# A change to a kernel

A Trainium2 kernel in raw Bass. Each change is traced through the code before it is run; then its result is given, and at the end why.

## The inputs

From the reference program:

~~~python
kernel_name = 'mk_gnn_resnorm_d4_gnn_r16_31a147'
~~~

The reference program's inputs, by name, type and shape:

~~~text
x: float32 [6250, 64]
src: int32 [206250]
dst: int32 [206250]
edge_attr_64: float32 [206250, 64]
L0_gnn_W: float32 [64, 128]
L0_gnn_b: float32 [64]
L1_gnn_W0: float32 [64, 64]
L1_gnn_b0: float32 [64]
L1_gnn_gamma0: float32 [64]
L1_gnn_beta0: float32 [64]
L1_gnn_W1: float32 [64, 64]
L1_gnn_b1: float32 [64]
L1_gnn_gamma1: float32 [64]
L1_gnn_beta1: float32 [64]
L1_gnn_W2: float32 [64, 64]
L1_gnn_b2: float32 [64]
L1_gnn_gamma2: float32 [64]
L1_gnn_beta2: float32 [64]
L2_gnn_W1: float32 [32, 68]
L2_gnn_b1: float32 [32]
L2_gnn_W2: float32 [6, 32]
L2_gnn_b2: float32 [6]
L3_gnn_W1: float32 [64, 64]
L3_gnn_b1: float32 [64]
L3_gnn_W2: float32 [64, 64]
L3_gnn_b2: float32 [64]
~~~

## The kernel

This version passes the check below. Parts that the changes do not touch are left out, as marked.

~~~python
from contextlib import ExitStack
import concourse.bass as bass
from concourse import mybir
F32 = mybir.dt.float32
F16 = mybir.dt.float16
BF16 = mybir.dt.bfloat16
I32 = mybir.dt.int32
ALU = mybir.AluOpType
ACT = mybir.ActivationFunctionType
AX = mybir.AxisListType
P = 128
N = 6250
NE = 206250
D = 64
NT = 49
NP_ = NT * P
NB = 403
NC = NB * 4
WD = 8
WC = WD * NT
NW = NP_ // WD
WPT = P // WD
BPT = 8
RX = 4
QS = 4
NPASS = 10
NSLOT = 7
HALF = [(0, 25), (25, 49)]
EPS = 1e-5
def hold(eng, *pairs):
    vals = [(s, eng.snap(v)) for s, v in pairs]
    for s, v in vals:
        eng.wait_ge(s, v)
class Chain:
    def __init__(self, eng, sem):
        self.eng, self.sem, self.n = eng, sem, 0
    def op(self, ins):
        self.n += 1
        ins.then_inc(self.sem, 1)
        return (self.sem, self.n)
    def here(self):
        return (self.sem, self.n)
    def wait(self, *marks):
        for s, v in marks:
            self.eng.wait_ge(s, v)
def build(nc, I, out):
    with ExitStack() as G:
        def sb(ctx, name, shape, dt):
            return ctx.enter_context(nc.sbuf_tensor(name, shape, dt))
        def ps(ctx, name, shape, dt):
            return ctx.enter_context(nc.psum_tensor(name, shape, dt))
        def sem(name):
            return G.enter_context(nc.semaphore(name))
        a_fwd = nc.dram_tensor("a_fwd", (NT, P, NT * P), BF16).ap()
        a_bwd = nc.dram_tensor("a_bwd", (NT, P, NT, P), BF16).ap()
        d_win = nc.dram_tensor("d_win", (7, P, 2), I32).ap()
        d_blk = nc.dram_tensor("d_blk", (QS, P, 2), I32).ap()
        X = sb(G, "X", [P, NT, D], F32)
        S = sb(G, "S", [P, NT, D + 1], F32)
        ident = sb(G, "ident", [P, P], F32)
        identb = sb(G, "identb", [P, P], BF16)
        M = sb(G, "M", [P, P], F32)
        AB = ExitStack()
        Kn = sb(AB, "Kn", [P, NC + 8], F32)
        Ln = sb(AB, "Ln", [P, NC + 8], F32)
        dstp = sb(AB, "dstp", [P, NB, 4], F32)
        srci = sb(AB, "srci", [P, NB, 4], I32)
        tabw = sb(AB, "tabw", [1, 7 * P * 2], I32)
        tabb = sb(AB, "tabb", [1, QS * P * 2], I32)
        iotaw = sb(AB, "iotaw", [P, WC], F16)
        iotap = sb(AB, "iotap", [P, P], F32)
        iotah = sb(AB, "iotah", [P, P], F16)
        wtab = sb(AB, "wtab", [P, NW], F32)
        ttab = sb(AB, "ttab", [P, NT], F32)
# ... lines 75 to 78 left out
def prep(nc, I, sem, sb, ps, V):
    Kn, Ln, dstp, srci = V["Kn"], V["Ln"], V["dstp"], V["srci"]
    ident, identb, M, X, S = V["ident"], V["identb"], V["M"], V["X"], V["S"]
    iotaw, iotap, iotah, wtab, ttab = V["iotaw"], V["iotap"], V["iotah"], V["wtab"], V["ttab"]
    tabw, tabb, d_win, d_blk = V["tabw"], V["tabb"], V["d_win"], V["d_blk"]
    REG = [(P, slice(0, 3)), (NB - 3 * P, slice(3, 4))]
    with ExitStack() as C:
# ... lines 86 to 99 left out
        cxB = sb(C, "cxB", [P, NC], F32)
        cnB = sb(C, "cnB", [P, NC], F32)
        mk = sb(C, "mk", [P, NC], F32)
        m2 = sb(C, "m2", [P, NC], F32)
        up = sb(C, "up", [P, NC], F32)
        dn = sb(C, "dn", [P, NC], F32)
        it = sb(C, "it", [P, NC], I32)
        itw = sb(C, "itw", [P, NW], I32)
# ... lines 108 to 111 left out
        lo7 = sb(C, "lo7", [P, 7], F32)
        hi7 = sb(C, "hi7", [P, 7], F32)
        r1 = sb(C, "r1", [P, 7], F32)
        r0 = sb(C, "r0", [P, 7], F32)
        wi = sb(C, "wi", [P, 7, 2], I32)
        wj = sb(C, "wj", [P, 7, 2], I32)
        wf = sb(C, "wf", [P, 7, 2], F32)
        bank = [ps(C, f"pa{i}", [P, 512], F32) for i in range(4)]
        s_ld, s_gp, s_pe, s_v, s_a, s_tb, s_x = (sem(f"a_{n}") for n in ("ld", "gp", "pe", "v", "a", "tb", "x"))
        b = C.enter_context(nc.Block())
        V_EDGE, V_BLK, V_WIN = [], [], []
        @b.vector
        def _(e):
# ... lines 125 to 158 left out
            e.wait_ge(s_gp, 12)
            c.op(e.tensor_copy(wtab[:, :], itw[:, :]))
# ... lines 161 to 165 left out
            c.op(e.tensor_scalar(up[:, :], it[:, :], 1.0, None, ALU.add))
            c.op(e.tensor_scalar(dn[:, :], it[:, :], -1.0, float(NC), ALU.mult, ALU.add))
            c.wait(c.here())
            c.op(e.tensor_scalar(hi7[:, :], lo7[:, :], float(WD - 1), None, ALU.add))
            c.wait(c.here())
            e.wait_ge(s_a, 24)
            for g in range(7):
                c.op(e.tensor_scalar(m2[:, :], cnB[:, :], hi7[:, g:g + 1], None, ALU.is_le))
                c.wait(c.here())
                c.op(e.scalar_tensor_tensor(out=mk[:, :], in0=cxB[:, :], scalar=lo7[:, g:g + 1], in1=m2[:, :],
                                            op0=ALU.is_ge, op1=ALU.mult))
                c.wait(c.here())
                c.op(e.tensor_tensor(m2[:, :], mk[:, :], up[:, :], ALU.mult))
                c.wait(c.here())
                c.op(e.tensor_reduce(r1[:, g:g + 1], m2[:, :], AX.X, ALU.max))
                c.op(e.tensor_tensor(mk[:, :], mk[:, :], dn[:, :], ALU.mult))
                c.wait(c.here())
                c.op(e.tensor_reduce(r0[:, g:g + 1], mk[:, :], AX.X, ALU.max))
            c.wait(c.here())
            c.op(e.tensor_scalar(wf[:, :, 0], r0[:, :], -1.0, float(NC), ALU.mult, ALU.add))
            c.wait(c.here())
            c.op(e.tensor_tensor(wf[:, :, 1], r1[:, :], wf[:, :, 0], ALU.subtract))
            c.wait(c.here())
            c.op(e.tensor_scalar(wf[:, :, 1], wf[:, :, 1], 1.0, 3.0, ALU.max, ALU.add))
            c.wait(c.here())
            c.op(e.tensor_copy(wj[:, :, :], wf[:, :, :]))
            c.wait(c.here())
            c.op(e.tensor_copy(wi[:, :, 0], wj[:, :, 0]))
            c.op(e.tensor_scalar(wj[:, :, 1], wj[:, :, 1], -4, None, ALU.bitwise_and))
            c.wait(c.here())
            c.op(e.tensor_tensor(wi[:, :, 1], wf[:, :, 0], wj[:, :, 1], ALU.add))
            V_WIN.append(c.n)
            c.wait(c.here())
        @b.sync
        def _(e):
            for dst, src in ((si, I["src"]), (di, I["dst"])):
                e.dma_start(dst[:, 0:3, :], src[0:3 * P, :].rearrange("(q p) n -> p q n", p=P)).then_inc(s_ld, 16)
                e.dma_start(dst[0:NB - 3 * P, 3, :], src[3 * P:NB, :]).then_inc(s_ld, 16)
            e.dma_start(X[:, :, :], I["x"].rearrange("(t p) f -> p t f", p=P)).then_inc(s_x, 16)
            e.wait_ge(s_v, V_BLK[0])
            for q in range(QS):
                n = min(P, NB - q * P)
                e.dma_start(d_blk[q, 0:n, :], bi[0:n, q, :]).then_inc(s_tb, 16)
            e.wait_ge(s_v, V_WIN[0])
            e.dma_start(d_win.rearrange("g p k -> p g k"), wi[:, :, :]).then_inc(s_tb, 16)
            e.wait_ge(s_tb, 16 * (QS + 1))
            e.dma_start(tabw[:, :], d_win.rearrange("g p k -> (g p k)").rearrange("(a n) -> a n", a=1)).then_inc(s_tb, 16)
            e.dma_start(tabb[:, 0:2 * NB], d_blk.rearrange("q p k -> (q p k)")[0:2 * NB].rearrange("(a n) -> a n", a=1)).then_inc(s_tb, 16)
            e.wait_ge(s_tb, 16 * (QS + 3))
            e.wait_ge(s_x, 16)
        @b.gpsimd
        def _(e):
# ... lines 218 to 229 left out
            g.op(e.iota(it[:, :], pattern=[[1, NC]], base=0, channel_multiplier=0))
            g.op(e.iota(itw[:, :], pattern=[[WC, NW]], base=0, channel_multiplier=0))
# ... lines 232 to 238 left out
        def _(e):
            e.wait_ge(s_gp, 12)
# ... lines 241 to 278 left out
def edges(nc, I, sem, sb, ps, V):
    Kn, Ln, dstp, srci = V["Kn"], V["Ln"], V["dstp"], V["srci"]
    ident, identb, S = V["ident"], V["identb"], V["S"]
    iotaw, iotap, iotah, wtab, ttab = V["iotaw"], V["iotap"], V["iotah"], V["wtab"], V["ttab"]
    tabw, tabb, a_fwd, a_bwd = V["tabw"], V["tabb"], V["a_fwd"], V["a_bwd"]
    with ExitStack() as C:
        xg = [sb(C, f"xg{r}", [P, 4, D], F32) for r in range(RX)]
        eg = [sb(C, f"eg{r}", [P, 4 * D], F32) for r in range(RX)]
        msg = [sb(C, f"msg{r}", [P, 4, D + 1], F32) for r in range(2)]
        oh = [sb(C, f"oh{r}", [P, 4, P], F32) for r in range(2)]
        wk = [sb(C, f"wk{r}", [P, 4, WC], BF16) for r in range(2)]
        wl = [sb(C, f"wl{r}", [P, 4, P], BF16) for r in range(2)]
        stage = sb(C, "stage", [P, 2, NT, P], BF16)
        stgT = sb(C, "stgT", [P, NT, P], BF16)
        pw = [ps(C, f"pw{r}", [P, 512], F32) for r in range(2)]
        pm = [ps(C, f"pm{r}", [P, 512], F32) for r in range(2)]
        pt = [ps(C, f"pt{r}", [P, 1024], BF16) for r in range(2)]
        s_x = [sem(f"b_x{r}") for r in range(RX)]
        s_e = [sem(f"b_e{r}") for r in range(RX)]
        s_use, s_one = sem("b_use"), sem("b_one")
        s_oh, s_mm, s_sv = sem("b_oh"), sem("b_mm"), sem("b_sv")
        s_wo, s_wm, s_wv = sem("b_wo"), sem("b_wm"), sem("b_wv")
        s_tt, s_te = sem("b_tt"), sem("b_te")
        s_af, s_ab, s_free = sem("b_af"), sem("b_ab"), sem("b_free")
        def tiles(e, k):
            return (e.value_load(tabb[0:1, bass.ds(2 * k, 1)], min_val=0, max_val=NT - 1),
                    e.value_load(tabb[0:1, bass.ds(2 * k + 1, 1)], min_val=1, max_val=NT))
        def chunks(e, w):
            return (e.value_load(tabw[0:1, bass.ds(2 * w, 1)], min_val=0, max_val=NC),
                    e.value_load(tabw[0:1, bass.ds(2 * w + 1, 1)], min_val=4, max_val=NC + 4))
        b = C.enter_context(nc.Block())
        @b.sync
        def _(e):
            for k in range(NB):
                if k >= RX:
                    e.wait_ge(s_use, k - RX + 1)
                e.dma_start(eg[k % RX][:, :], I["e"][k]).then_inc(s_e[k % RX], 16)
                t = k // BPT - 1
                if t >= 0 and t < NT and k % BPT == 5:
                    e.wait_ge(s_wv, WPT * t + WPT + 2)
                    e.dma_start(a_fwd[t], stage[:, t % 2, :, :].rearrange("p s n -> p (s n)")).then_inc(s_af, 16)
                    e.wait_ge(s_te, 7 * t + 9)
                    e.dma_start(a_bwd[:, :, t, :].rearrange("s p l -> p s l"), stgT[:, :, :]).then_inc(s_ab, 16)
                if t >= 0 and t < NT and k % BPT == 7:
                    e.wait_ge(s_af, 16 * (t + 1))
                    e.wait_ge(s_ab, 16 * (t + 1))
                    e.sem_inc(s_free, 1)
        @b.gpsimd
        def _(e):
            for k in range(NB):
                if k >= RX:
                    e.wait_ge(s_use, k - RX + 1)
                for m in range(4):
                    e.indirect_dma_start(xg[k % RX][:, m, :], None, I["x"],
                                         bass.IndirectOffsetOnAxis(ap=srci[:, k, m:m + 1], axis=0)) \
                        .then_inc(s_x[k % RX], 16)
        @b.vector
        def _(e):
            for r in range(2):
                e.memset(msg[r][:, :, D:D + 1], 1.0).then_inc(s_one, 1)
            kk, kp, wv = (e.alloc_register(n) for n in ("v_kk", "v_kp", "v_wv"))
            wk_k, wk_p, wk_v = (e.alloc_register(n) for n in ("v_wk", "v_wp", "v_ww"))
            for r in (kk, kp, wk_k, wk_p):
                e.reg_mov(r, 0)
            def block(t, u):
                k = t * BPT + u
                r, h = u % RX, u % 2
                i = t * (BPT // RX) + u // RX + 1
                e.reg_add(wv, kp, 2)
                e.reg_mov(kp, kk)
                t0, t1 = tiles(e, k)
                hold(e, (s_x[r], 64 * i), (s_e[r], 16 * i), (s_mm, wv))
                e.tensor_tensor(msg[h][:, :, 0:D], xg[r][:, :, :], eg[r][:, :].rearrange("p (m f) -> p m f", m=4),
                                ALU.mult).then_inc(s_use, 1)
                with e.Fori(t0, t1) as j:
                    hold(e, (s_mm, wv))
                    for m in range(4):
                        ins = e.tensor_scalar(oh[h][:, m, :], iotap[:, :], ttab[:, bass.ds(j, 1)],
                                              dstp[:, bass.ds(k, 1), m], ALU.add, ALU.is_equal)
                    ins.then_inc(s_oh, 1)
                    e.reg_add(kk, kk, 1)
                    e.reg_add(wv, kk, 2)
            def window(t, u):
                w = t * WPT + u
                h = u % 2
                e.reg_add(wk_v, wk_p, 2)
                e.reg_mov(wk_p, wk_k)
                c0, c1 = chunks(e, w)
                with e.Fori(c0, c1, 4) as j:
                    hold(e, (s_wm, wk_v))
                    for m in range(4):
                        c = j + m
                        e.tensor_scalar(wl[h][:, m, :], iotah[:, :], Ln[:, bass.ds(c, 1)], None, ALU.is_equal)
                        ins = e.tensor_scalar(wk[h][:, m, :], iotaw[:, :], wtab[:, bass.ds(w, 1)],
                                              Kn[:, bass.ds(c, 1)], ALU.add, ALU.is_equal)
                    ins.then_inc(s_wo, 1)
                    e.reg_add(wk_k, wk_k, 1)
                    e.reg_add(wk_v, wk_k, 2)
            with e.Fori(0, NT) as t:
                for u in range(BPT):
                    block(t, u)
                    window(t, 2 * u)
                    window(t, 2 * u + 1)
            for u in range(NB - NT * BPT):
                block(NT + u // BPT, u % BPT)
        @b.tensor
        def _(e):
            e.wait_ge(s_one, 2)
            e.sem_inc(s_mm, 2)
            e.sem_inc(s_wm, 2)
            kk, wk_k = e.alloc_register("t_kk"), e.alloc_register("t_wk")
            e.reg_mov(kk, 1)
            e.reg_mov(wk_k, 1)
            def block(t, u):
                k = t * BPT + u
                h = u % 2
                t0, t1 = tiles(e, k)
                with e.Fori(t0, t1) as j:
                    hold(e, (s_sv, kk))
                    e.matmul(pm[h][:, 0:D + 1], ident[:, :], S[:, bass.ds(j, 1), :], start=True, stop=False)
                    hold(e, (s_oh, kk))
                    for m in range(4):
                        ins = e.matmul(pm[h][:, 0:D + 1], oh[h][:, m, :], msg[h][:, m, :], start=False, stop=(m == 3))
                    ins.then_inc(s_mm, 1)
                    e.reg_add(kk, kk, 1)
            def window(t, u):
                w = t * WPT + u
                h = u % 2
                c0, c1 = chunks(e, w)
                def trip(first):
                    if first:
                        hold(e, (s_wv, w + 1), (s_wo, wk_k))
                    else:
                        hold(e, (s_wo, wk_k))
                    for m in range(4):
                        ins = e.matmul(pw[h][:, 0:WC], wl[h][:, m, :], wk[h][:, m, :],
                                       start=first and m == 0, stop=(m == 3), skip_group_check=True)
                    ins.then_inc(s_wm, 1)
                    e.reg_add(wk_k, wk_k, 1)
                trip(True)
                with e.If(c0 + 4 < c1):
                    with e.Fori(c0 + 4, c1, 4):
                        trip(False)
            with e.Fori(0, NT) as t:
                for u in range(BPT):
                    block(t, u)
                    window(t, 2 * u)
                    window(t, 2 * u + 1)
                hold(e, (s_wv, WPT * t + WPT + 2))
                for g in range(7):
                    hold(e, (s_te, 7 * t + g + 1))
                    for m in range(7):
                        ins = e.transpose(pt[g % 2][:, m * P:(m + 1) * P], stage[:, bass.ds(t % 2, 1), 7 * g + m, :],
                                          identb[:, :])
                    ins.then_inc(s_tt, 1)
            for u in range(NB - NT * BPT):
                block(NT + u // BPT, u % BPT)
        @b.scalar
        def _(e):
            e.sem_inc(s_sv, 1)
            e.sem_inc(s_wv, 2)
            e.sem_inc(s_te, 2)
            e.sem_inc(s_free, 2)
            kk, wk_k = e.alloc_register("a_kk"), e.alloc_register("a_wk")
            e.reg_mov(kk, 3)
            e.reg_mov(wk_k, 2)
            def block(t, u):
                k = t * BPT + u
                t0, t1 = tiles(e, k)
                with e.Fori(t0, t1) as j:
                    hold(e, (s_mm, kk))
                    e.activation(S[:, bass.ds(j, 1), :], pm[u % 2][:, 0:D + 1], ACT.Copy).then_inc(s_sv, 1)
                    e.reg_add(kk, kk, 1)
            def window(t, u):
                w = t * WPT + u
                c0, c1 = chunks(e, w)
                with e.Fori(c0, c1, 4):
                    e.reg_add(wk_k, wk_k, 1)
                hold(e, (s_wm, wk_k))
                e.activation(stage[:, bass.ds(t % 2, 1), :, u * WD:(u + 1) * WD],
                             pw[u % 2][:, 0:WC].rearrange("p (d h) -> p h d", h=NT), ACT.Copy).then_inc(s_wv, 1)
            with e.Fori(0, NT) as t:
                hold(e, (s_free, t + 1))
                for u in range(BPT):
                    block(t, u)
                    window(t, 2 * u)
                    window(t, 2 * u + 1)
                hold(e, (s_free, t + 2))
                for g in range(7):
                    hold(e, (s_tt, 7 * t + g + 1))
                    e.activation(stgT[:, 7 * g:7 * g + 7, :], pt[g % 2][:, 0:7 * P].rearrange("p (a n) -> p a n", a=7),
                                 ACT.Copy).then_inc(s_te, 1)
            for u in range(NB - NT * BPT):
                block(NT + u // BPT, u % BPT)
class Lines:
# ... lines 474 to 482 left out
    def run(self, eng, e):
        for make, after, counted in self.q[eng]:
# ... lines 485 to 487 left out
            if counted:
                ins.then_inc(self.sems[eng], 1)
def layers(nc, I, out, sem, sb, ps, V):
    X, S, ident, M = V["X"], V["S"], V["ident"], V["M"]
    a_fwd, a_bwd = V["a_fwd"], V["a_bwd"].rearrange("s p a l -> s p (a l)")
    LAST = N - (NT - 1) * P
    with ExitStack() as C:
        Y = sb(C, "Y", [P, NT, D], F32)
        T = sb(C, "T", [P, NT, D], F32)
        U = sb(C, "U", [P, NT, D], F32)
        A = sb(C, "A", [P, NT, D], F32)
        R = sb(C, "R", [P, NT, D], F32)
        Z = sb(C, "Z", [P, NT, 3, D], BF16)
        slot = [sb(C, f"slot{r}", [P, 25 * P], BF16) for r in range(NSLOT)]
# ... lines 502 to 524 left out
        bank = [ps(C, f"pc{i}", [P, 512], F32) for i in range(8)]
        s_w, s_out = sem("c_w"), sem("c_out")
        s_a = [sem(f"c_a{r}") for r in range(NSLOT)]
        s_pm, s_pr, s_fr = sem("c_pm"), sem("c_pr"), sem("c_fr")
        L = Lines({k: sem("c_q" + k) for k in "vatg"})
# ... lines 530 to 559 left out
        wl = (s_w, 16 * len(loads))
        npass = [0]
        def aggregate(src, back, *after):
# ... lines 563 to 569 left out
            def load(e):
                with e.Fori(0, 7) as i:
                    for r in range(14):
                        c0, c1 = HALF[r % 2]
                        hold(e, (s_fr, 14 * i + (14 * 7 * p + r + 1)))
                        e.dma_start(slot[r % NSLOT][:, 0:(c1 - c0) * P],
                                    adj[bass.ds(i * 7 + r // 2, 1), :, c0 * P:c1 * P].rearrange("a p n -> (a p) n")) \
                            .then_inc(s_a[r % NSLOT], 16)
            def mul(e):
                with e.Fori(0, 7) as i:
                    for q in range(7):
                        hold(e, (s_pr, 7 * i + (NT * p + q + 1)))
                        for h, (c0, c1) in enumerate(HALF):
                            r = 2 * q + h
                            hold(e, (s_a[r % NSLOT], 32 * i + (16 * (14 * p + r // NSLOT + 1))))
                            for c in range(c0, c1):
                                ins = e.matmul(bank[q][:, 0:3 * D], slot[r % NSLOT][:, (c - c0) * P:(c - c0 + 1) * P],
                                               Z[:, c, :, :].rearrange("p a f -> p (a f)"), start=(c == 0), stop=(c == NT - 1))
                            ins.then_inc(s_fr, 1)
            def add(e):
                with e.Fori(0, 7) as i:
                    for q in range(7):
                        hold(e, (s_fr, 14 * i + (98 * p + 2 * q + 2 + NSLOT)))
                        e.tensor_reduce(A[:, bass.ds(i * 7 + q, 1), :].rearrange("p a f -> p (a f)"),
                                        bank[q][:, 0:3 * D].rearrange("p (a f) -> p f a", a=3), AX.X, ALU.add) \
                            .then_inc(s_pr, 1)
            L.raw("s", load)
            L.raw("t", mul, k4)
# ... lines 598 to 738 left out
        def _(e):
            L.run("s", e)
        @b.gpsimd
        def _(e):
            L.run("g", e)
            e.wait_ge(*wl)
        @b.scalar
        def _(e):
            L.run("a", e)
        @b.tensor
        def _(e):
            e.sem_inc(s_fr, NSLOT)
            L.run("t", e)
        @b.vector
        def _(e):
            e.sem_inc(s_pr, 7)
            L.run("v", e)
_WEIGHTS = ["L0_gnn_W", "L0_gnn_b"] + [f"L1_gnn_{k}{i}" for i in range(3) for k in ("W", "b", "gamma", "beta")] + \
    [f"L{j}_gnn_{k}{i}" for j in (2, 3) for i in (1, 2) for k in ("W", "b")]
def kernel(**inputs):
# ... lines 759 to 775 left out
    for n, v in laid.items():
        arrays[f"in_{n}"] = v
        args[n] = nc.dram_tensor(f"in_{n}", v.shape, _mybir.dt.from_np(v.dtype), kind="ExternalInput").ap()
    out = nc.dram_tensor("out_0", (N, D), F32, kind="ExternalOutput").ap()
# ... lines 780 to 783 left out
~~~

## The check

Each version is built for the chip and then run in the instruction-level simulator with its race detector on. The run must end, and the outputs must be finite and agree with the reference within bounds. A version can fail by a data race, a semaphore race, a deadlock, NaN or inf, wrong values, a read of memory that it has not written, or a refusal by the build. The simulator fills memory that was never written with NaN and refuses most reads of bytes that still belong to an earlier tile.

## Change 1, to the kernel above

~~~diff
--- before.py
+++ after.py
@@ -4,6 +4,7 @@
 F32 = mybir.dt.float32
 F16 = mybir.dt.float16
 BF16 = mybir.dt.bfloat16
+FP8 = mybir.dt.float8e4
 I32 = mybir.dt.int32
 ALU = mybir.AluOpType
 ACT = mybir.ActivationFunctionType
@@ -21,11 +22,14 @@
 NW = NP_ // WD
 WPT = P // WD
 BPT = 8
-RX = 4
+RX = 8
+NWS = 4
+CH = 3
+TG = 4
+CAP = 16
 QS = 4
 NPASS = 10
 NSLOT = 7
-HALF = [(0, 25), (25, 49)]
 EPS = 1e-5
 def hold(eng, *pairs):
     vals = [(s, eng.snap(v)) for s, v in pairs]
@@ -51,8 +55,8 @@
             return ctx.enter_context(nc.psum_tensor(name, shape, dt))
         def sem(name):
             return G.enter_context(nc.semaphore(name))
-        a_fwd = nc.dram_tensor("a_fwd", (NT, P, NT * P), BF16).ap()
-        a_bwd = nc.dram_tensor("a_bwd", (NT, P, NT, P), BF16).ap()
+        a_fwd = nc.dram_tensor("a_fwd", (NT, P, NT * P), FP8).ap()
+        a_bwd = nc.dram_tensor("a_bwd", (NT, P, NT * P), FP8).ap()
         d_win = nc.dram_tensor("d_win", (7, P, 2), I32).ap()
         d_blk = nc.dram_tensor("d_blk", (QS, P, 2), I32).ap()
         X = sb(G, "X", [P, NT, D], F32)
@@ -60,6 +64,7 @@
         ident = sb(G, "ident", [P, P], F32)
         identb = sb(G, "identb", [P, P], BF16)
         M = sb(G, "M", [P, P], F32)
+        vio = sb(G, "vio", [P, NT], F32)
         AB = ExitStack()
         Kn = sb(AB, "Kn", [P, NC + 8], F32)
         Ln = sb(AB, "Ln", [P, NC + 8], F32)
@@ -70,7 +75,6 @@
         iotaw = sb(AB, "iotaw", [P, WC], F16)
         iotap = sb(AB, "iotap", [P, P], F32)
         iotah = sb(AB, "iotah", [P, P], F16)
-        wtab = sb(AB, "wtab", [P, NW], F32)
         ttab = sb(AB, "ttab", [P, NT], F32)
         prep(nc, I, sem, sb, ps, locals())
         edges(nc, I, sem, sb, ps, locals())
@@ -79,7 +83,7 @@
 def prep(nc, I, sem, sb, ps, V):
     Kn, Ln, dstp, srci = V["Kn"], V["Ln"], V["dstp"], V["srci"]
     ident, identb, M, X, S = V["ident"], V["identb"], V["M"], V["X"], V["S"]
-    iotaw, iotap, iotah, wtab, ttab = V["iotaw"], V["iotap"], V["iotah"], V["wtab"], V["ttab"]
+    iotaw, iotap, iotah, ttab = V["iotaw"], V["iotap"], V["iotah"], V["ttab"]
     tabw, tabb, d_win, d_blk = V["tabw"], V["tabb"], V["d_win"], V["d_blk"]
     REG = [(P, slice(0, 3)), (NB - 3 * P, slice(3, 4))]
     with ExitStack() as C:
@@ -101,10 +105,6 @@
         cnB = sb(C, "cnB", [P, NC], F32)
         mk = sb(C, "mk", [P, NC], F32)
         m2 = sb(C, "m2", [P, NC], F32)
-        up = sb(C, "up", [P, NC], F32)
-        dn = sb(C, "dn", [P, NC], F32)
-        it = sb(C, "it", [P, NC], I32)
-        itw = sb(C, "itw", [P, NW], I32)
         itx = sb(C, "itx", [P, WC], I32)
         itp = sb(C, "itp", [P, P], I32)
         itt = sb(C, "itt", [P, NT], I32)
@@ -114,7 +114,6 @@
         r1 = sb(C, "r1", [P, 7], F32)
         r0 = sb(C, "r0", [P, 7], F32)
         wi = sb(C, "wi", [P, 7, 2], I32)
-        wj = sb(C, "wj", [P, 7, 2], I32)
         wf = sb(C, "wf", [P, 7, 2], F32)
         bank = [ps(C, f"pa{i}", [P, 512], F32) for i in range(4)]
         s_ld, s_gp, s_pe, s_v, s_a, s_tb, s_x = (sem(f"a_{n}") for n in ("ld", "gp", "pe", "v", "a", "tb", "x"))
@@ -156,44 +155,27 @@
             for k, q in REG:
                 c.op(e.tensor_scalar(bi[0:k, q, 1], bi[0:k, q, 1], 1.0, None, ALU.add))
             V_BLK.append(c.n)
-            e.wait_ge(s_gp, 12)
-            c.op(e.tensor_copy(wtab[:, :], itw[:, :]))
+            e.wait_ge(s_gp, 10)
             c.op(e.tensor_copy(iotaw[:, :], itx[:, :]))
             c.op(e.tensor_copy(iotap[:, :], itp[:, :]))
             c.op(e.tensor_copy(iotah[:, :], itp[:, :]))
             c.op(e.tensor_copy(ttab[:, :], itt[:, :]))
             c.op(e.tensor_copy(lo7[:, :], itg[:, :]))
-            c.op(e.tensor_scalar(up[:, :], it[:, :], 1.0, None, ALU.add))
-            c.op(e.tensor_scalar(dn[:, :], it[:, :], -1.0, float(NC), ALU.mult, ALU.add))
             c.wait(c.here())
             c.op(e.tensor_scalar(hi7[:, :], lo7[:, :], float(WD - 1), None, ALU.add))
             c.wait(c.here())
             e.wait_ge(s_a, 24)
+            c.op(e.tensor_tensor_scan(mk[:, :], cxB[:, :], cxB[:, :], 0.0, ALU.max, ALU.max))
+            c.op(e.tensor_tensor_scan(m2[:, ::-1], cnB[:, ::-1], cnB[:, ::-1], 1e9, ALU.min, ALU.min))
+            c.wait(c.here())
             for g in range(7):
-                c.op(e.tensor_scalar(m2[:, :], cnB[:, :], hi7[:, g:g + 1], None, ALU.is_le))
-                c.wait(c.here())
-                c.op(e.scalar_tensor_tensor(out=mk[:, :], in0=cxB[:, :], scalar=lo7[:, g:g + 1], in1=m2[:, :],
-                                            op0=ALU.is_ge, op1=ALU.mult))
-                c.wait(c.here())
-                c.op(e.tensor_tensor(m2[:, :], mk[:, :], up[:, :], ALU.mult))
-                c.wait(c.here())
-                c.op(e.tensor_reduce(r1[:, g:g + 1], m2[:, :], AX.X, ALU.max))
-                c.op(e.tensor_tensor(mk[:, :], mk[:, :], dn[:, :], ALU.mult))
-                c.wait(c.here())
-                c.op(e.tensor_reduce(r0[:, g:g + 1], mk[:, :], AX.X, ALU.max))
-            c.wait(c.here())
-            c.op(e.tensor_scalar(wf[:, :, 0], r0[:, :], -1.0, float(NC), ALU.mult, ALU.add))
-            c.wait(c.here())
-            c.op(e.tensor_tensor(wf[:, :, 1], r1[:, :], wf[:, :, 0], ALU.subtract))
-            c.wait(c.here())
-            c.op(e.tensor_scalar(wf[:, :, 1], wf[:, :, 1], 1.0, 3.0, ALU.max, ALU.add))
-            c.wait(c.here())
-            c.op(e.tensor_copy(wj[:, :, :], wf[:, :, :]))
-            c.wait(c.here())
-            c.op(e.tensor_copy(wi[:, :, 0], wj[:, :, 0]))
-            c.op(e.tensor_scalar(wj[:, :, 1], wj[:, :, 1], -4, None, ALU.bitwise_and))
-            c.wait(c.here())
-            c.op(e.tensor_tensor(wi[:, :, 1], wf[:, :, 0], wj[:, :, 1], ALU.add))
+                c.op(e.tensor_scalar(cxB[:, :], mk[:, :], lo7[:, g:g + 1], 0.0, ALU.is_lt, ALU.add, accum_out=r0[:, g:g + 1]))
+                c.op(e.tensor_scalar(cnB[:, :], m2[:, :], hi7[:, g:g + 1], 0.0, ALU.is_le, ALU.add, accum_out=r1[:, g:g + 1]))
+            c.wait(c.here())
+            c.op(e.tensor_scalar(wf[:, :, 0], r0[:, :], 1.0, None, ALU.add))
+            c.wait(c.here())
+            c.op(e.tensor_copy(wi[:, :, 0], r0[:, :]))
+            c.op(e.tensor_tensor(wi[:, :, 1], r1[:, :], wf[:, :, 0], ALU.max))
             V_WIN.append(c.n)
             c.wait(c.here())
         @b.sync
@@ -227,8 +209,6 @@
             last = N - (NT - 1) * P
             g.op(e.affine_select(out=M[:, :], in_=M[:, :], compare_op=ALU.is_ge, fill=0.0,
                                  base=last - 1, pattern=[[0, P]], channel_multiplier=-1))
-            g.op(e.iota(it[:, :], pattern=[[1, NC]], base=0, channel_multiplier=0))
-            g.op(e.iota(itw[:, :], pattern=[[WC, NW]], base=0, channel_multiplier=0))
             g.op(e.iota(itx[:, :], pattern=[[1, WC]], base=0, channel_multiplier=0))
             g.op(e.iota(itp[:, :], pattern=[[1, P]], base=0, channel_multiplier=0))
             g.op(e.iota(itt[:, :], pattern=[[P, NT]], base=0, channel_multiplier=0))
@@ -237,7 +217,7 @@
         rows = [(a, m) for a in range(2) for m in range(4)]
         @b.tensor
         def _(e):
-            e.wait_ge(s_gp, 12)
+            e.wait_ge(s_gp, 10)
             e.wait_ge(s_v, V_EDGE[0])
             n = 0
             for a, m in tp:
@@ -278,34 +258,51 @@
                 n += 1
 def edges(nc, I, sem, sb, ps, V):
     Kn, Ln, dstp, srci = V["Kn"], V["Ln"], V["dstp"], V["srci"]
-    ident, identb, S = V["ident"], V["identb"], V["S"]
-    iotaw, iotap, iotah, wtab, ttab = V["iotaw"], V["iotap"], V["iotah"], V["wtab"], V["ttab"]
+    ident, identb, S, vio = V["ident"], V["identb"], V["S"], V["vio"]
+    iotaw, iotap, iotah, ttab = V["iotaw"], V["iotap"], V["iotah"], V["ttab"]
     tabw, tabb, a_fwd, a_bwd = V["tabw"], V["tabb"], V["a_fwd"], V["a_bwd"]
+    ENG = mybir.EngineType
     with ExitStack() as C:
         xg = [sb(C, f"xg{r}", [P, 4, D], F32) for r in range(RX)]
         eg = [sb(C, f"eg{r}", [P, 4 * D], F32) for r in range(RX)]
         msg = [sb(C, f"msg{r}", [P, 4, D + 1], F32) for r in range(2)]
         oh = [sb(C, f"oh{r}", [P, 4, P], F32) for r in range(2)]
-        wk = [sb(C, f"wk{r}", [P, 4, WC], BF16) for r in range(2)]
-        wl = [sb(C, f"wl{r}", [P, 4, P], BF16) for r in range(2)]
+        ohx = sb(C, "ohx", [P, 4, P], F32)
+        wk = [sb(C, f"wk{r}", [P, CH, WC], BF16) for r in range(NWS)]
+        wl = [sb(C, f"wl{r}", [P, CH, P], BF16) for r in range(NWS)]
+        wkx = sb(C, "wkx", [P, CH, WC], BF16)
+        wlx = sb(C, "wlx", [P, CH, P], BF16)
         stage = sb(C, "stage", [P, 2, NT, P], BF16)
-        stgT = sb(C, "stgT", [P, NT, P], BF16)
-        pw = [ps(C, f"pw{r}", [P, 512], F32) for r in range(2)]
+        stg8 = sb(C, "stg8", [P, 2, NT * P], FP8)
+        stgT = sb(C, "stgT", [P, NT, TG * P], FP8)
+        junk = sb(C, "junk", [P, NT * P], FP8)
+        ncap = sb(C, "ncap", [P, 1], F32)
+        pw = [ps(C, f"pw{r}", [P, 512], F32) for r in range(3)]
         pm = [ps(C, f"pm{r}", [P, 512], F32) for r in range(2)]
+        pmx = ps(C, "pmx", [P, 512], F32)
         pt = [ps(C, f"pt{r}", [P, 1024], BF16) for r in range(2)]
         s_x = [sem(f"b_x{r}") for r in range(RX)]
         s_e = [sem(f"b_e{r}") for r in range(RX)]
         s_use, s_one = sem("b_use"), sem("b_one")
         s_oh, s_mm, s_sv = sem("b_oh"), sem("b_mm"), sem("b_sv")
+        s_oy, s_my, s_sy = sem("b_oy"), sem("b_my"), sem("b_sy")
         s_wo, s_wm, s_wv = sem("b_wo"), sem("b_wm"), sem("b_wv")
-        s_tt, s_te = sem("b_tt"), sem("b_te")
-        s_af, s_ab, s_free = sem("b_af"), sem("b_ab"), sem("b_free")
+        s_xo, s_xm = sem("b_xo"), sem("b_xm")
+        s_tt, s_te, s_c8 = sem("b_tt"), sem("b_te"), sem("b_c8")
+        s_af, s_ab = sem("b_af"), sem("b_ab")
+        def values(e, tab, at, n):
+            r = nc.values_load_multi_w_load_instructions(
+                tab[0:1, at:at + n], engines=[e.engine], min_val=0, max_val=NC,
+                skip_runtime_bounds_check_because="the tables hold chunk and tile numbers made on the chip")
+            return r[1]
         def tiles(e, k):
-            return (e.value_load(tabb[0:1, bass.ds(2 * k, 1)], min_val=0, max_val=NT - 1),
-                    e.value_load(tabb[0:1, bass.ds(2 * k + 1, 1)], min_val=1, max_val=NT))
-        def chunks(e, w):
-            return (e.value_load(tabw[0:1, bass.ds(2 * w, 1)], min_val=0, max_val=NC),
-                    e.value_load(tabw[0:1, bass.ds(2 * w + 1, 1)], min_val=4, max_val=NC + 4))
+            t0, t1 = values(e, tabb, 2 * k, 2)
+            return t0.with_bounds(min_val=0, max_val=NT - 1), t1.with_bounds(min_val=1, max_val=NT)
+        def pairs(e, k):
+            v = values(e, tabw, 4 * k, 4)
+            return [(v[2 * i].with_bounds(min_val=0, max_val=NC), v[2 * i + 1].with_bounds(min_val=1, max_val=NC + 1)) for i in range(2)]
+        def side(t, u):
+            return (t - 1, u - 1) if t >= 1 and 1 <= u <= 7 else None
         b = C.enter_context(nc.Block())
         @b.sync
         def _(e):
@@ -313,16 +310,20 @@
                 if k >= RX:
                     e.wait_ge(s_use, k - RX + 1)
                 e.dma_start(eg[k % RX][:, :], I["e"][k]).then_inc(s_e[k % RX], 16)
-                t = k // BPT - 1
-                if t >= 0 and t < NT and k % BPT == 5:
-                    e.wait_ge(s_wv, WPT * t + WPT + 2)
-                    e.dma_start(a_fwd[t], stage[:, t % 2, :, :].rearrange("p s n -> p (s n)")).then_inc(s_af, 16)
-                    e.wait_ge(s_te, 7 * t + 9)
-                    e.dma_start(a_bwd[:, :, t, :].rearrange("s p l -> p s l"), stgT[:, :, :]).then_inc(s_ab, 16)
-                if t >= 0 and t < NT and k % BPT == 7:
-                    e.wait_ge(s_af, 16 * (t + 1))
-                    e.wait_ge(s_ab, 16 * (t + 1))
-                    e.sem_inc(s_free, 1)
+                t, u = divmod(k, BPT)
+                if u == 4 and 1 <= t <= NT:
+                    if t >= 2:
+                        e.wait_ge(s_af, 16 * (t - 1))
+                    e.wait_ge(s_c8, t)
+                    e.dma_start(a_fwd[t - 1], stg8[:, (t - 1) % 2, :]).then_inc(s_af, 16)
+                if (u == 2 and t >= 2 and (t - 1) % TG == 0) or k == NB - 1:
+                    q = (t - 2) // TG if k < NB - 1 else (NT - 1) // TG
+                    n = min(TG, NT - TG * q)
+                    e.wait_ge(s_te, 7 * (TG * q + n))
+                    e.dma_start(a_bwd[:, :, TG * q * P:(TG * q + n) * P].rearrange("s p l -> p s l"),
+                                stgT[:, :, 0:n * P]).then_inc(s_ab, 16)
+            e.wait_ge(s_af, 16 * NT)
+            e.wait_ge(s_ab, 16 * ((NT + TG - 1) // TG))
         @b.gpsimd
         def _(e):
             for k in range(NB):
@@ -336,140 +337,150 @@
         def _(e):
             for r in range(2):
                 e.memset(msg[r][:, :, D:D + 1], 1.0).then_inc(s_one, 1)
-            kk, kp, wv = (e.alloc_register(n) for n in ("v_kk", "v_kp", "v_wv"))
-            wk_k, wk_p, wk_v = (e.alloc_register(n) for n in ("v_wk", "v_wp", "v_ww"))
-            for r in (kk, kp, wk_k, wk_p):
-                e.reg_mov(r, 0)
-            def block(t, u):
-                k = t * BPT + u
-                r, h = u % RX, u % 2
-                i = t * (BPT // RX) + u // RX + 1
-                e.reg_add(wv, kp, 2)
-                e.reg_mov(kp, kk)
+            e.memset(ncap[:, :], -float(CAP)).then_inc(s_one, 1)
+            cy, cx = e.alloc_register("v_cy"), e.alloc_register("v_cx")
+            e.reg_mov(cy, 1)
+            e.reg_mov(cx, 1)
+            def hits(o, k, tile):
+                return e.scalar_tensor_tensor(out=o[:, :, :], in0=iotap[:, :].unsqueeze(1).to_broadcast([P, 4, P]),
+                                              scalar=ttab[:, bass.ds(tile, 1)],
+                                              in1=dstp[:, k, :].unsqueeze(2).to_broadcast([P, 4, P]),
+                                              op0=ALU.add, op1=ALU.is_equal)
+            def block(k):
+                r, h = k % RX, k % 2
                 t0, t1 = tiles(e, k)
-                hold(e, (s_x[r], 64 * i), (s_e[r], 16 * i), (s_mm, wv))
+                e.wait_ge(s_x[r], 64 * (k // RX + 1))
+                e.wait_ge(s_e[r], 16 * (k // RX + 1))
+                if k >= 2:
+                    e.wait_ge(s_mm, k - 1)
                 e.tensor_tensor(msg[h][:, :, 0:D], xg[r][:, :, :], eg[r][:, :].rearrange("p (m f) -> p m f", m=4),
                                 ALU.mult).then_inc(s_use, 1)
-                with e.Fori(t0, t1) as j:
-                    hold(e, (s_mm, wv))
-                    for m in range(4):
-                        ins = e.tensor_scalar(oh[h][:, m, :], iotap[:, :], ttab[:, bass.ds(j, 1)],
-                                              dstp[:, bass.ds(k, 1), m], ALU.add, ALU.is_equal)
-                    ins.then_inc(s_oh, 1)
-                    e.reg_add(kk, kk, 1)
-                    e.reg_add(wv, kk, 2)
-            def window(t, u):
-                w = t * WPT + u
-                h = u % 2
-                e.reg_add(wk_v, wk_p, 2)
-                e.reg_mov(wk_p, wk_k)
-                c0, c1 = chunks(e, w)
-                with e.Fori(c0, c1, 4) as j:
-                    hold(e, (s_wm, wk_v))
-                    for m in range(4):
-                        c = j + m
-                        e.tensor_scalar(wl[h][:, m, :], iotah[:, :], Ln[:, bass.ds(c, 1)], None, ALU.is_equal)
-                        ins = e.tensor_scalar(wk[h][:, m, :], iotaw[:, :], wtab[:, bass.ds(w, 1)],
-                                              Kn[:, bass.ds(c, 1)], ALU.add, ALU.is_equal)
-                    ins.then_inc(s_wo, 1)
-                    e.reg_add(wk_k, wk_k, 1)
-                    e.reg_add(wk_v, wk_k, 2)
-            with e.Fori(0, NT) as t:
-                for u in range(BPT):
-                    block(t, u)
-                    window(t, 2 * u)
-                    window(t, 2 * u + 1)
-            for u in range(NB - NT * BPT):
-                block(NT + u // BPT, u % BPT)
+                with e.If(t0 + 1 < t1):
+                    with e.Fori(t0 + 1, t1) as j:
+                        hold(e, (s_my, cy))
+                        hits(ohx, k, j).then_inc(s_oy, 1)
+                        e.reg_add(cy, cy, 1)
+                hits(oh[h], k, t0).then_inc(s_oh, 1)
+            def marks(o, l, w, c):
+                e.tensor_tensor(l[:, :, :], iotah[:, :].unsqueeze(1).to_broadcast([P, CH, P]),
+                                Ln[:, bass.ds(c, CH)].unsqueeze(2).to_broadcast([P, CH, P]), ALU.is_equal)
+                for m in range(CH):
+                    ins = e.tensor_scalar(o[:, m, :], iotaw[:, :], float(WC * w), Kn[:, bass.ds(c + m, 1)],
+                                          ALU.add, ALU.is_equal)
+                return ins
+            def window(w, c0, c1):
+                if w >= NWS:
+                    e.wait_ge(s_wm, w - NWS + 1)
+                marks(wk[w % NWS], wl[w % NWS], w, c0).then_inc(s_wo, 1)
+                with e.If(c0 + CH < c1):
+                    with e.Fori(c0 + CH, c1, CH) as j:
+                        hold(e, (s_xm, cx))
+                        marks(wkx, wlx, w, j).then_inc(s_xo, 1)
+                        e.reg_add(cx, cx, 1)
+            for k in range(NB):
+                block(k)
+                if 2 * k < NW:
+                    for i, c in enumerate(pairs(e, k)):
+                        window(2 * k + i, *c)
         @b.tensor
         def _(e):
-            e.wait_ge(s_one, 2)
-            e.sem_inc(s_mm, 2)
-            e.sem_inc(s_wm, 2)
-            kk, wk_k = e.alloc_register("t_kk"), e.alloc_register("t_wk")
-            e.reg_mov(kk, 1)
-            e.reg_mov(wk_k, 1)
-            def block(t, u):
-                k = t * BPT + u
-                h = u % 2
+            e.wait_ge(s_one, 3)
+            e.sem_inc(s_xm, 1)
+            e.sem_inc(s_my, 1)
+            cy, cx = e.alloc_register("t_cy"), e.alloc_register("t_cx")
+            e.reg_mov(cy, 1)
+            e.reg_mov(cx, 1)
+            def gather(o, k, tile, hot):
+                e.matmul(o[:, 0:D + 1], ident[:, :], S[:, bass.ds(tile, 1), :], start=True, stop=False)
+                for m in range(4):
+                    ins = e.matmul(o[:, 0:D + 1], hot[:, m, :], msg[k % 2][:, m, :], start=False, stop=(m == 3))
+                return ins
+            def block(k):
                 t0, t1 = tiles(e, k)
-                with e.Fori(t0, t1) as j:
-                    hold(e, (s_sv, kk))
-                    e.matmul(pm[h][:, 0:D + 1], ident[:, :], S[:, bass.ds(j, 1), :], start=True, stop=False)
-                    hold(e, (s_oh, kk))
-                    for m in range(4):
-                        ins = e.matmul(pm[h][:, 0:D + 1], oh[h][:, m, :], msg[h][:, m, :], start=False, stop=(m == 3))
-                    ins.then_inc(s_mm, 1)
-                    e.reg_add(kk, kk, 1)
-            def window(t, u):
-                w = t * WPT + u
-                h = u % 2
-                c0, c1 = chunks(e, w)
-                def trip(first):
-                    if first:
-                        hold(e, (s_wv, w + 1), (s_wo, wk_k))
-                    else:
-                        hold(e, (s_wo, wk_k))
-                    for m in range(4):
-                        ins = e.matmul(pw[h][:, 0:WC], wl[h][:, m, :], wk[h][:, m, :],
-                                       start=first and m == 0, stop=(m == 3), skip_group_check=True)
-                    ins.then_inc(s_wm, 1)
-                    e.reg_add(wk_k, wk_k, 1)
-                trip(True)
-                with e.If(c0 + 4 < c1):
-                    with e.Fori(c0 + 4, c1, 4):
-                        trip(False)
-            with e.Fori(0, NT) as t:
-                for u in range(BPT):
-                    block(t, u)
-                    window(t, 2 * u)
-                    window(t, 2 * u + 1)
-                hold(e, (s_wv, WPT * t + WPT + 2))
-                for g in range(7):
-                    hold(e, (s_te, 7 * t + g + 1))
-                    for m in range(7):
-                        ins = e.transpose(pt[g % 2][:, m * P:(m + 1) * P], stage[:, bass.ds(t % 2, 1), 7 * g + m, :],
-                                          identb[:, :])
-                    ins.then_inc(s_tt, 1)
-            for u in range(NB - NT * BPT):
-                block(NT + u // BPT, u % BPT)
+                if k >= 1:
+                    e.wait_ge(s_sv, k)
+                with e.If(t0 + 1 < t1):
+                    with e.Fori(t0 + 1, t1) as j:
+                        hold(e, (s_sy, cy), (s_oy, cy))
+                        gather(pmx, k, j, ohx).then_inc(s_my, 1)
+                        e.reg_add(cy, cy, 1)
+                e.wait_ge(s_oh, k + 1)
+                gather(pm[k % 2], k, t0, oh[k % 2]).then_inc(s_mm, 1)
+            def window(w, c0, c1):
+                o = pw[w % 3][:, 0:WC]
+                k, l = wk[w % NWS], wl[w % NWS]
+                e.wait_ge(s_wo, w + 1)
+                if w >= 3:
+                    e.wait_ge(s_wv, w - 2)
+                for m in range(CH - 1):
+                    e.matmul(o, l[:, m, :], k[:, m, :], start=(m == 0), stop=False, skip_group_check=True)
+                with e.If(c0 + CH < c1):
+                    with e.Fori(c0 + CH, c1, CH):
+                        hold(e, (s_xo, cx))
+                        for m in range(CH):
+                            ins = e.matmul(o, wlx[:, m, :], wkx[:, m, :], start=False, stop=False, skip_group_check=True)
+                        ins.then_inc(s_xm, 1)
+                        e.reg_add(cx, cx, 1)
+                e.matmul(o, l[:, CH - 1, :], k[:, CH - 1, :], start=False, stop=True, skip_group_check=True).then_inc(s_wm, 1)
+            def turn(t, g):
+                n = 7 * t + g
+                if g == 0:
+                    e.wait_ge(s_wv, WPT * (t + 1))
+                if n >= 2:
+                    e.wait_ge(s_te, n - 1)
+                for m in range(7):
+                    ins = e.transpose(pt[n % 2][:, m * P:(m + 1) * P], stage[:, t % 2, 7 * g + m, :], identb[:, :])
+                ins.then_inc(s_tt, 1)
+            for k in range(NB):
+                block(k)
+                if 2 * k < NW:
+                    for i, c in enumerate(pairs(e, k)):
+                        window(2 * k + i, *c)
+                if side(*divmod(k, BPT)):
+                    turn(*side(*divmod(k, BPT)))
         @b.scalar
         def _(e):
-            e.sem_inc(s_sv, 1)
-            e.sem_inc(s_wv, 2)
-            e.sem_inc(s_te, 2)
-            e.sem_inc(s_free, 2)
-            kk, wk_k = e.alloc_register("a_kk"), e.alloc_register("a_wk")
-            e.reg_mov(kk, 3)
-            e.reg_mov(wk_k, 2)
-            def block(t, u):
-                k = t * BPT + u
+            e.sem_inc(s_sy, 1)
+            e.wait_ge(s_one, 3)
+            cy = e.alloc_register("a_cy")
+            e.reg_mov(cy, 2)
+            def block(k):
                 t0, t1 = tiles(e, k)
-                with e.Fori(t0, t1) as j:
-                    hold(e, (s_mm, kk))
-                    e.activation(S[:, bass.ds(j, 1), :], pm[u % 2][:, 0:D + 1], ACT.Copy).then_inc(s_sv, 1)
-                    e.reg_add(kk, kk, 1)
-            def window(t, u):
-                w = t * WPT + u
-                c0, c1 = chunks(e, w)
-                with e.Fori(c0, c1, 4):
-                    e.reg_add(wk_k, wk_k, 1)
-                hold(e, (s_wm, wk_k))
-                e.activation(stage[:, bass.ds(t % 2, 1), :, u * WD:(u + 1) * WD],
-                             pw[u % 2][:, 0:WC].rearrange("p (d h) -> p h d", h=NT), ACT.Copy).then_inc(s_wv, 1)
-            with e.Fori(0, NT) as t:
-                hold(e, (s_free, t + 1))
-                for u in range(BPT):
-                    block(t, u)
-                    window(t, 2 * u)
-                    window(t, 2 * u + 1)
-                hold(e, (s_free, t + 2))
-                for g in range(7):
-                    hold(e, (s_tt, 7 * t + g + 1))
-                    e.activation(stgT[:, 7 * g:7 * g + 7, :], pt[g % 2][:, 0:7 * P].rearrange("p (a n) -> p a n", a=7),
-                                 ACT.Copy).then_inc(s_te, 1)
-            for u in range(NB - NT * BPT):
-                block(NT + u // BPT, u % BPT)
+                with e.If(t0 + 1 < t1):
+                    with e.Fori(t0 + 1, t1) as j:
+                        hold(e, (s_my, cy))
+                        e.activation(S[:, bass.ds(j, 1), :], pmx[:, 0:D + 1], ACT.Copy).then_inc(s_sy, 1)
+                        e.reg_add(cy, cy, 1)
+                e.wait_ge(s_mm, k + 1)
+                e.activation(S[:, bass.ds(t0, 1), :], pm[k % 2][:, 0:D + 1], ACT.Copy).then_inc(s_sv, 1)
+            def window(w):
+                t, u = divmod(w, WPT)
+                e.wait_ge(s_wm, w + 1)
+                e.activation(stage[:, t % 2, :, u * WD:(u + 1) * WD],
+                             pw[w % 3][:, 0:WC].rearrange("p (d h) -> p h d", h=NT), ACT.Copy).then_inc(s_wv, 1)
+            def turned(t, g):
+                n = 7 * t + g
+                flat = stage[:, t % 2, :, :].rearrange("p s l -> p (s l)")
+                if g == 0:
+                    e.wait_ge(s_wv, WPT * (t + 1))
+                    if t % TG == 0 and t:
+                        e.wait_ge(s_ab, 16 * (t // TG))
+                    if t >= 2:
+                        e.wait_ge(s_af, 16 * (t - 1))
+                    e.activation(stg8[:, t % 2, :], flat, ACT.Copy, saturate=False).then_inc(s_c8, 1)
+                if g == 4:
+                    e.activation(junk[:, :], flat, ACT.Relu, bias=ncap[:, :], accum_out=vio[:, t:t + 1], saturate=False)
+                e.wait_ge(s_tt, n + 1)
+                e.activation(stgT[:, 7 * g:7 * g + 7, (t % TG) * P:(t % TG + 1) * P],
+                             pt[n % 2][:, 0:7 * P].rearrange("p (a n) -> p a n", a=7), ACT.Copy,
+                             saturate=False).then_inc(s_te, 1)
+            for k in range(NB):
+                block(k)
+                if 2 * k < NW:
+                    window(2 * k)
+                    window(2 * k + 1)
+                if side(*divmod(k, BPT)):
+                    turned(*side(*divmod(k, BPT)))
 class Lines:
     def __init__(self, sems):
         self.sems, self.n = sems, {k: 0 for k in sems}
@@ -489,7 +500,7 @@
                 ins.then_inc(self.sems[eng], 1)
 def layers(nc, I, out, sem, sb, ps, V):
     X, S, ident, M = V["X"], V["S"], V["ident"], V["M"]
-    a_fwd, a_bwd = V["a_fwd"], V["a_bwd"].rearrange("s p a l -> s p (a l)")
+    a_fwd, a_bwd = V["a_fwd"], V["a_bwd"]
     LAST = N - (NT - 1) * P
     with ExitStack() as C:
         Y = sb(C, "Y", [P, NT, D], F32)
@@ -498,7 +509,7 @@
         A = sb(C, "A", [P, NT, D], F32)
         R = sb(C, "R", [P, NT, D], F32)
         Z = sb(C, "Z", [P, NT, 3, D], BF16)
-        slot = [sb(C, f"slot{r}", [P, 25 * P], BF16) for r in range(NSLOT)]
+        slot = [sb(C, f"slot{r}", [P, NT * P], FP8) for r in range(NSLOT)]
         tin = [sb(C, f"tin{r}", [D, 4, P], F32) for r in range(2)]
         cnt = sb(C, "cnt", [P, NT], F32)
         dv1 = sb(C, "dv1", [P, NT], F32)
@@ -569,27 +580,22 @@
             adj = a_bwd if back else a_fwd
             def load(e):
                 with e.Fori(0, 7) as i:
-                    for r in range(14):
-                        c0, c1 = HALF[r % 2]
-                        hold(e, (s_fr, 14 * i + (14 * 7 * p + r + 1)))
-                        e.dma_start(slot[r % NSLOT][:, 0:(c1 - c0) * P],
-                                    adj[bass.ds(i * 7 + r // 2, 1), :, c0 * P:c1 * P].rearrange("a p n -> (a p) n")) \
-                            .then_inc(s_a[r % NSLOT], 16)
+                    for q in range(NSLOT):
+                        hold(e, (s_fr, 7 * i + (NT * p + q + 1)))
+                        e.dma_start(slot[q][:, :], adj[bass.ds(i * 7 + q, 1), :, :].rearrange("a p n -> (a p) n")) \
+                            .then_inc(s_a[q], 16)
             def mul(e):
                 with e.Fori(0, 7) as i:
-                    for q in range(7):
-                        hold(e, (s_pr, 7 * i + (NT * p + q + 1)))
-                        for h, (c0, c1) in enumerate(HALF):
-                            r = 2 * q + h
-                            hold(e, (s_a[r % NSLOT], 32 * i + (16 * (14 * p + r // NSLOT + 1))))
-                            for c in range(c0, c1):
-                                ins = e.matmul(bank[q][:, 0:3 * D], slot[r % NSLOT][:, (c - c0) * P:(c - c0 + 1) * P],
-                                               Z[:, c, :, :].rearrange("p a f -> p (a f)"), start=(c == 0), stop=(c == NT - 1))
-                            ins.then_inc(s_fr, 1)
+                    for q in range(NSLOT):
+                        hold(e, (s_pr, 7 * i + (NT * p + q + 1)), (s_a[q], 16 * i + 16 * (7 * p + 1)))
+                        for c in range(NT):
+                            ins = e.matmul(bank[q][:, 0:3 * D], slot[q][:, c * P:(c + 1) * P],
+                                           Z[:, c, :, :].rearrange("p a f -> p (a f)"), start=(c == 0), stop=(c == NT - 1))
+                        ins.then_inc(s_fr, 1)
             def add(e):
                 with e.Fori(0, 7) as i:
-                    for q in range(7):
-                        hold(e, (s_fr, 14 * i + (98 * p + 2 * q + 2 + NSLOT)))
+                    for q in range(NSLOT):
+                        hold(e, (s_fr, 7 * i + (NT * p + q + 1 + NSLOT)))
                         e.tensor_reduce(A[:, bass.ds(i * 7 + q, 1), :].rearrange("p a f -> p (a f)"),
                                         bank[q][:, 0:3 * D].rearrange("p (a f) -> p f a", a=3), AX.X, ALU.add) \
                             .then_inc(s_pr, 1)
~~~

### Trace

1. Inventory, in diff order.
- Constants: FP8 added; RX 4→8; NWS=4, CH=3, TG=4, CAP=16; HALF removed.
- `a_fwd`, `a_bwd`: FP8, both (49,128,6272). `vio` added, `wtab` removed.
- prep: `up`, `dn`, `it`, `itw`, `wj` removed; s_gp target 12→10; window table made by two scans and 14 counting ops.
- edges: pools and semaphores recast; PSUM pw×3, pm×2, pmx, pt×2; the outer loops unrolled in Python; first trip separated from extra trips.
- layers: seven whole-row FP8 slots; new s_fr and s_a arithmetic.

2. Space in edges. Lasting: X 12544, S 12740, small 1476, AB 38868, near 65.6 KB. Local: xg 8192, eg 8192, msg 2080, oh and ohx 6144, wk/wl 12480, wkx/wlx 3120, stage 25088, stg8 12544, stgT 25088, junk 6272, near 109.2 KB. The total near 175 KB is far below 208 KiB. PSUM is 3+2+1+2 = 8 banks, exactly all. In layers, slots shrink from 7×6400 to 7×6272 bytes.

3. s_gp. Two iotas leave, and both waits of 12 become 10. `wtab` is replaced by the immediate `float(WC * w)`, at most 392·783 = 306936, exact in fp32.

4. Window table. Does the new range still cover all chunks? Old: chunks with cn ≤ hi and cx ≥ lo. New c0 counts prefix-max < lo, so it is the first chunk with cx ≥ lo, never later than the old c0. New c1 counts suffix-min ≤ hi, so it is one past the last cn ≤ hi, never earlier than the end of those chunks. It is a superset, and extra chunks match nothing in `is_equal`. An empty window gives c1 = c0+1 through `ALU.max` with wf. With c0 = 1612 the read ends at 1615, inside the 1620 columns of Kn and Ln, whose padding is filled in lines left out.

5. Ordering there. The scans wait for s_a 24; `c.wait(c.here())` stands before cxB and cnB are reused as dump outputs. r0 and r1 columns are distinct, and a wait precedes wf and wi. cxB is rewritten seven times by VectorE with no wait between: write after write on one strict FIFO queue, never read afterwards. The Trainium skill's DRAIN text ("VectorE: DVE Perf Modes") warns of same-engine read after write, which does not occur on these dumps. A slight doubt remains over the detector.

6. block(k), first trips. k=0: VectorE waits s_x 64 and s_e 16, writes msg[0], possibly ohx, then oh[0] with s_oh=1. TensorE waits s_oh 1 and gives s_mm 1; ScalarE writes S[t0], s_sv 1. k=2: VectorE waits s_mm 1, so block 0 has finished with msg[0] and oh[0]. TensorE at k waits s_sv k, which covers pm[k%2] of k-2 and all S writes of k-1, extras included because ScalarE issued them before that activation in FIFO. k=402: table index 804..805, the last of 2·NB=806.

7. Extra tiles. s_my is seeded 1, VectorE cy starts at 1: first ohx passes, second needs 2, after the first gather. ScalarE waits from 2. s_sy is seeded 1; the second gather needs 2, after pmx is read. Extras use j > t0 while the final gather uses t0, so S addresses are disjoint. All three engines run extras before t0; no cycle.

8. Input slots. With RX=8, slot r is refilled after `s_use >= k-7`, meaning block k-8 is consumed. Four gathers make 64 and the waiter asks for the full 64·(k//8+1); no partial count is accepted.

9. window(w). w=4: `wait_ge(s_wm, 1)` frees slot 0. w=3: TensorE waits s_wv 1, freeing pw[0]. Extras: s_xm seeded 1, s_xo counted from 1 by both sides. VectorE posts s_wo before the extras, so TensorE can enter and consume wkx. Is an accumulation broken by the extras? One start at m=0, then all in the same bank without another start; the last main matmul bears s_wm. PE completes in order, so it covers all reads. Last w=783 at k=391; table index ends at 1568, within 1792.

10. stage reuse. Tile t is turned at k=8(t+1)+1..+7. Tile t+2 first writes stage at k=8(t+2), after ScalarE waited for s_tt of g=6. The fp8 copy and junk read are on ScalarE, after `wait_ge(s_wv, WPT*(t+1))`, which also closes its own read after write. No DMA reads stage now. ncap is covered by s_one 3.

11. stg8 and a_fwd. Tile 2 waits s_af 16, tile 0's store. Could tile 1's partial increments fill it? Sync issues tile 1 only after `s_af >= 16`. Closed. Last store at k=396, t=49, waits s_c8 49, posted at ScalarE k=393.

12. stgT and a_bwd. t=5 at k=42 gives q=0 and waits s_te 28; tile 3 ended at k=39. ScalarE at k=41 (tile 4) waits s_ab 16. Does sync reach k=42? It needs s_use 35, already met, and c8≥4 at k=36, posted at k=33. No cycle. Near the end, k=394 sends q=11; ScalarE at 393 waits 192 = 12 stores, reachable. k=402 sends q=12, n=1, waits 343. Total 13 stores, matching the final wait (49+3)//4=13. Only one such store is ever in flight, since later s_te values depend on the s_ab wait.

13. Transposes. n=7t+g selects pt[n%2]; n=2 waits s_te 1, bank 0 evacuated. 7·128 bf16 is 1792 bytes, one bank, even unit runs.

14. layers. n=49p+7i+q. Load waits s_fr n+1 with seed 7: group n-7 done. Mul waits s_pr n+1 seeded 7, and s_a[q] at 16(7p+i+1), the correct use number. Add waits s_fr n+8: group n done. The DRAM stores have been waited by sync before edges ends. Whether left-out aggregate lines use s_fr is unseen.

15. Operands. stage holds edge multiplicities; e4m3 is exact to 16. FP8 stationary against BF16 moving: the Trainium skill does not forbid it. Reversed slices, `saturate=False`, the multi-value load and many unrolled register loads rest on the builder. `vio` has no printed reader, harmless unless a count passes 16.

16. Weighing. No printed order or count fails. The riskiest new access is the stgT overwrite at each fourth tile, closed by `e.wait_ge(s_ab, 16 * (t // TG))`. Remaining doubt: a build refusal, or the detector's view of cxB. Forecast: a pass.

Verdict before the run: it passes the check (chance of passing: 75 in 100).

### Result

The version failed with a data race.

~~~text
RaceCondition: Single-core race (core 0)
WRITE(cxB) without proper synchronization with prior op WRITE(cxB) which is DVE instruction #40, but this WRITE is only synchronized with DVE instructions through #39.
Prior Instruction I-102 : DVE TensorScalarPtr wait:S[a_v]>=39 out=[dt.float32@cxB_set:[[1612, 128], [1, 1612]], dt.float32@r0_set:[[7, 128], [1, 1]]] in=[dt.float32@mk_set:[[1612, 128], [1, 1612]], dt.float32@lo7_set:[[7, 128], [1, 1]], 0] op0=AluOpType.is_lt reverse0=False op1=AluOpType.add reverse1=False apply_transpose=False is_tensor_scalar_addr=False is_scalar_tensor_tensor=False is_tensor_tensor_scan=False negate_second_output=False  update:S[a_v]++1
Current Instruction I-104 : DVE TensorScalarPtr out=[dt.float32@cxB_set:[[1612, 128], [1, 1612]], dt.float32@r0_set+1:[[7, 128], [1, 1]]] in=[dt.float32@mk_set:[[1612, 128], [1, 1612]], dt.float32@lo7_set+1:[[7, 128], [1, 1]], 0] op0=AluOpType.is_lt reverse0=False op1=AluOpType.add reverse1=False apply_transpose=False is_tensor_scalar_addr=False is_scalar_tensor_tensor=False is_tensor_tensor_scan=False negate_second_output=False  update:S[a_v]++1
~~~

## Why change 1 failed

Another version passed the same check. Against the failing version (the hunks that bear on the fault; 3 others are left out):

~~~diff
--- before.py
+++ after.py
@@ -169,6 +169,7 @@
             c.op(e.tensor_tensor_scan(m2[:, ::-1], cnB[:, ::-1], cnB[:, ::-1], 1e9, ALU.min, ALU.min))
             c.wait(c.here())
             for g in range(7):
+                c.wait(c.here())
                 c.op(e.tensor_scalar(cxB[:, :], mk[:, :], lo7[:, g:g + 1], 0.0, ALU.is_lt, ALU.add, accum_out=r0[:, g:g + 1]))
                 c.op(e.tensor_scalar(cnB[:, :], m2[:, :], hi7[:, g:g + 1], 0.0, ALU.is_le, ALU.add, accum_out=r1[:, g:g + 1]))
             c.wait(c.here())
@@ -302,7 +303,7 @@
             v = values(e, tabw, 4 * k, 4)
             return [(v[2 * i].with_bounds(min_val=0, max_val=NC), v[2 * i + 1].with_bounds(min_val=1, max_val=NC + 1)) for i in range(2)]
         def side(t, u):
-            return (t - 1, u - 1) if t >= 1 and 1 <= u <= 7 else None
+            return (t - 1, u - 1) if 1 <= t <= NT and 1 <= u <= 7 else None
         b = C.enter_context(nc.Block())
         @b.sync
         def _(e):
~~~

The loop `for g in range(7)` sends each counting op's full-width result to the same place: `cxB[:, :]` for r0, `cnB[:, :]` for r1. The last `c.wait(c.here())` stands before the loop and covers DVE instructions through #39. Trip g=0 writes `cxB` as #40 (I-102). Trip g=1 writes `cxB` again (I-104) with no wait on #40, and this is the pair the message names. `cnB` has the same pattern, which no run reported separately.

The deciding rule comes from the message: two VectorE instructions that write the same bytes need a wait or an explicit drain between them, even on one engine. FIFO issue on VectorE does not satisfy the check. The added `c.wait(c.here())` at the top of the trip waits for both ops of the previous trip, so it orders both buffers.

On a chip the printed lines show no harm. The two dumps are never read afterwards, r0 and r1 use distinct columns, and `c.wait(c.here())` after the loop precedes their use. The order of the dead writes changes no result, so the added wait only meets the checker's demand. The old loop also reused `mk` and `m2`, but a `c.wait(c.here())` stood between conflicting accesses.

The trace in hindsight. Step 5 found the exact lines, "write after write on one strict FIFO queue, never read afterwards", and closed them by queue order and by the data being dead. It kept only "a slight doubt" over the detector, which step 16 repeated, and still forecast that FIFO order would be accepted for same-engine writes. The check refused exactly this pair of writes, and the old loop's waits after nearly every op were the printed sign.

Step 10 missed a second fault. It gave the turn as k=8(t+1)+1..+7 and never ran the last trips. In `side`, k=401 is (50, 1) and returns (49, 0), a tile that does not exist. `turn` and `turned` then execute `e.wait_ge(s_wv, WPT*(t+1))` for 16·50 = 800, while `s_wv` receives only 784 increments. TensorE and ScalarE would hang; this was not run, since the race stopped the version first. The passing version lacks the fault: its `side` requires `1 <= t <= NT`. Step 16's "No printed order or count fails" was therefore false twice.

To carry over. When a loop's ops gain a shared dump output beside `accum_out`, check for a semaphore wait between successive writes to that dump, even on one engine and even if nobody reads it. When a tile loop is flattened over a longer block count, evaluate the guard at the last indices.
